# A change to a kernel

A Trainium2 kernel in Tile for eight cores. Each change is traced through the code before it is run; then its result is given, and at the end why.

## The inputs

From the reference program:

~~~python
kernel_name = 'mk_prb_d1_jaxref_r8_7908f4'
~~~

The reference program's inputs, by name, type and shape, before any split over the cores:

~~~text
L0_attn_x: bfloat16 [16, 512, 128]
L0_attn_Wqkv: bfloat16 [384, 128]
L0_attn_Wout: bfloat16 [128, 128]
L0_ffn_Wq: bfloat16 [128, 128]
L0_ffn_Wk_c: bfloat16 [128, 32]
L0_ffn_Wv_c: bfloat16 [128, 32]
L0_ffn_Wk: bfloat16 [32, 128]
L0_ffn_Wv: bfloat16 [32, 128]
L0_ffn_Wo: bfloat16 [128, 128]
L0_ffn_W_shared_in: bfloat16 [128, 512]
L0_ffn_W_shared_out: bfloat16 [256, 128]
L0_ffn_W1_shared: bfloat16 [128, 512]
L0_ffn_W2_experts: bfloat16 [8, 256, 128]
L0_ffn_Wg_gate: bfloat16 [128, 2]
L0_ffn_We_gate: bfloat16 [128, 8]
L0_ffn_group_bias: bfloat16 [2]
L0_ffn_expert_bias: bfloat16 [8]
L0_ffn_norm1_w: bfloat16 [128]
L0_ffn_norm2_w: bfloat16 [128]
~~~

## The kernel

This version passes the check below.

~~~python
import numpy as np
from concourse import mybir
from concourse.masks import make_identity
ACT = mybir.ActivationFunctionType
ALU = mybir.AluOpType
AX = mybir.AxisListType
BF = mybir.dt.bfloat16
F32 = mybir.dt.float32
EPS = 1e-6
SCALE = float(1.0 / np.sqrt(8.0))
SAFE = 64.0
EXP_FLOOR = float(np.exp(-50.0))
def input_shard_spec():
    return {"L0_attn_x": (("core_a", "core_b", "hbm"), None, None)}
def _crow(i):
    return 32 + 8 * i if i < 4 else 8 * (i - 4)
def _tables():
    inv = 1.0 / 10000.0 ** (np.arange(0, 8, 2, dtype=np.float32) / 8)
    ang = np.arange(512, dtype=np.float32)[:, None] * inv[None, :]
    d = (np.arange(128) % 8) // 2
    a = ang[:, d].T.reshape(128, 128, 4).transpose(0, 2, 1).reshape(128, 512)
    rope = np.stack([np.cos(a), np.sin(a)], 1).astype(np.float32)
    p = np.arange(128) % 64
    cf = np.zeros((128, 64), np.float32)
    ones = np.zeros((128, 4, 32), np.float32)
    blk = np.zeros((128, 16), np.float32)
    crA = [_crow(i) for i in range(4)]
    crB = [_crow(i) for i in range(4, 8)]
    for i in range(8):
        cf[p // 8 == i, i] = 1
        cf[p == _crow(i), 8 + i] = 1
    cf[:, 16] = ~np.isin(p, crA)
    cf[:, 17] = ~np.isin(p, crB)
    cf[:, 18] = np.isin(p, crA)
    cf[:, 19] = np.isin(p, crB)
    cf[:, 20] = EXP_FLOOR
    for i in range(4):
        ones[:, i, 8 * i:8 * i + 8] = 1
        for j in range(4):
            cf[:, 32 + 4 * i + j] = j < i
            cf[:, 48 + 4 * i + j] = j > i
    blk[np.arange(128), np.arange(128) // 8] = 1
    return rope, cf, np.concatenate([ones.reshape(128, 128), blk], 1)
def kernel(tc, ins, outs):
    nc = tc.nc
    V, S, T, G = nc.vector, nc.scalar, nc.tensor, nc.gpsimd
    x_d = ins["L0_attn_x"]
    import ml_dtypes
    rope_np, cf_np, cb_np = _tables()
    rope_d = nc.inline_tensor(rope_np.reshape(128, 1024), name="rope_c")
    f32_d = nc.inline_tensor(cf_np, name="f32_c")
    bf_d = nc.inline_tensor(cb_np.astype(ml_dtypes.bfloat16), name="bf_c")
    with tc.sbuf_pool(name="cst", bufs=1) as cst, tc.sbuf_pool(name="wk", bufs=2) as wk, \
            tc.sbuf_pool(name="ep", bufs=8) as ep, \
            tc.psum_pool(name="ps_e", bufs=2) as ps_e, tc.psum_pool(name="ps_a", bufs=1) as ps_a, \
            tc.psum_pool(name="ps_w", bufs=2) as ps_w:
        def wtile(dt=F32, n=512, name="w"):
            t = ps_w.tile([128, 2048 // (2 if dt == BF else 4)], dt, name="wps", tag="w")
            return t
        x_sb = cst.tile([128, 2, 4, 128], BF, name="x_sb")
        for b in range(2):
            nc.sync.dma_start(out=x_sb[:, b], in_=x_d[b].rearrange("(p a) d -> p a d", a=4))
        cf = cst.tile([128, 64], F32, name="cf")
        nc.sync.dma_start(out=cf[:], in_=f32_d[:, :])
        wqkv = cst.tile([128, 3, 128], BF, name="wqkv")
        nc.scalar.dma_start(out=wqkv[:], in_=ins["L0_attn_Wqkv"].rearrange("(a p) d -> p a d", p=128))
        cb = cst.tile([128, 144], BF, name="cb")
        nc.scalar.dma_start(out=cb[:], in_=bf_d[:, :])
        ones_i = cb[:, 0:128].rearrange("p (i k) -> p i k", i=4)
        blk = cb[:, 128:144]
        rope = cst.tile([128, 2, 512], F32, name="rope")
        nc.sync.dma_start(out=rope[:].rearrange("p a t -> p (a t)"), in_=rope_d[:, :])
        def load(name, shape, src, eng=nc.sync):
            t = cst.tile(shape, BF, name=name)
            eng.dma_start(out=t[:], in_=src)
            return t
        wq = load("wq", [128, 128], ins["L0_ffn_Wq"][:, :])
        wkvc = cst.tile([128, 64], BF, name="wkvc")
        nc.sync.dma_start(out=wkvc[:, 0:32], in_=ins["L0_ffn_Wk_c"][:, :])
        nc.scalar.dma_start(out=wkvc[:, 32:64], in_=ins["L0_ffn_Wv_c"][:, :])
        wkv = cst.tile([64, 2, 128], BF, name="wkv")
        G.memset(wkv[:], 0.0)
        nc.sync.dma_start(out=wkv[0:32, 0, :], in_=ins["L0_ffn_Wk"][:, :])
        nc.scalar.dma_start(out=wkv[32:64, 1, :], in_=ins["L0_ffn_Wv"][:, :])
        wo = load("wo", [128, 128], ins["L0_ffn_Wo"][:, :], nc.scalar)
        wout = load("wout", [128, 128], ins["L0_attn_Wout"][:, :], nc.scalar)
        wsi = load("wsi", [128, 512], ins["L0_ffn_W_shared_in"][:, :])
        w1s = load("w1s", [128, 512], ins["L0_ffn_W1_shared"][:, :], nc.scalar)
        wso = load("wso", [128, 2, 128], ins["L0_ffn_W_shared_out"].rearrange("(c p) d -> p c d", p=128))
        w2e = cst.tile([128, 2, 8, 128], BF, name="w2e")
        for c in range(2):
            eng = nc.sync if c == 0 else nc.scalar
            eng.dma_start(out=w2e[:, c], in_=ins["L0_ffn_W2_experts"][:, 128 * c:128 * c + 128, :].rearrange("e p d -> p e d"))
        wg = cst.tile([128, 10], BF, name="wg")
        nc.sync.dma_start(out=wg[:, 0:8], in_=ins["L0_ffn_We_gate"][:, :])
        nc.sync.dma_start(out=wg[:, 8:10], in_=ins["L0_ffn_Wg_gate"][:, :])
        gb = cst.tile([1, 10], BF, name="gb")
        nc.sync.dma_start(out=gb[0:1, 0:8], in_=ins["L0_ffn_expert_bias"].rearrange("(o e) -> o e", o=1))
        nc.sync.dma_start(out=gb[0:1, 8:10], in_=ins["L0_ffn_group_bias"].rearrange("(o e) -> o e", o=1))
        n12 = cst.tile([1, 2, 128], BF, name="n12")
        nc.scalar.dma_start(out=n12[0:1, 0, :], in_=ins["L0_ffn_norm1_w"].rearrange("(o e) -> o e", o=1))
        nc.scalar.dma_start(out=n12[0:1, 1, :], in_=ins["L0_ffn_norm2_w"].rearrange("(o e) -> o e", o=1))
        ident = cst.tile([128, 128], BF, name="ident")
        make_identity(nc, ident[:])
        mhalf = cst.tile([128, 4], F32, name="mhalf")
        G.memset(mhalf[:], -0.5)
        one_r = cst.tile([1, 128], BF, name="one_r")
        G.memset(one_r[:], 1.0)
        vpad = []
        mpad = []
        for k in range(4):
            vp = cst.tile([128, 4, 4, 4, 32], BF, name=f"vpad{k}")
            G.memset(vp[:].rearrange("p a b c d -> p (a b c d)").bitcast(mybir.dt.uint32), 0)
            vpad.append(vp)
        for k in range(4):
            mp = cst.tile([128, 4, 128], BF, name=f"mpad{k}")
            G.memset(mp[:].rearrange("p a b -> p (a b)").bitcast(mybir.dt.uint32), 0)
            mpad.append(mp)
        xnf = cst.tile([128, 2, 4, 128], F32, name="xnf")
        xn = cst.tile([128, 2, 2, 4, 128], BF, name="xn")
        xnT = cst.tile([128, 2, 2, 512], BF, name="xnT")
        def rsqrt_small(out, in_, mul, add):
            t = wk.tile([128, 4], F32, name="rs_t")
            G.tensor_scalar(t[:], in_, scalar1=mul, scalar2=add, op0=ALU.mult, op1=ALU.add)
            G.tensor_tensor(out, t[:], mhalf[:], op=ALU.pow)
        for b in range(2):
            st = wk.tile([128, 4, 6], F32, name="st")
            ag = wk.tile([128, 4, 2], F32, name="ag")
            for a in range(4):
                V.bn_stats(st[:, a, :], x_sb[:, b, a, :])
            for a in range(4):
                V.bn_aggr(ag[:, a, :], st[:, a, :])
            rs = wk.tile([128, 4], F32, name="rs")
            rsqrt_small(rs[:], ag[:, :, 1], 1.0, 1e-5)
            for a in range(4):
                V.tensor_scalar(xn[:, b, 0, a, :], x_sb[:, b, a, :], scalar1=ag[:, a, 0:1], scalar2=rs[:, a:a + 1],
                                op0=ALU.subtract, op1=ALU.mult)
            for a in range(4):
                G.tensor_scalar(xnf[:, b, a, :], x_sb[:, b, a, :], scalar1=ag[:, a, 0:1], scalar2=rs[:, a:a + 1],
                                op0=ALU.subtract, op1=ALU.mult)
            G.tensor_tensor(xn[:, b, 1], xnf[:, b], xn[:, b, 0], op=ALU.subtract)
            for h in range(2):
                tp = wtile(BF)
                for a in range(4):
                    T.transpose(tp[:, 128 * a:128 * a + 128], xn[:, b, h, a, :], ident[:])
                (V.tensor_copy if h == 0 else S.copy)(xnT[:, b, h, :], tp[:, 0:512])
        wT = cst.tile([128, 4, 128], BF, name="wT")
        tp = wtile(BF)
        for a in range(4):
            T.transpose(tp[:, 128 * a:128 * a + 128], wqkv[:, a, :] if a < 3 else wout[:], ident[:])
        V.tensor_copy(wT[:].rearrange("p a b -> p (a b)"), tp[:, 0:512])
        wkvcT = cst.tile([64, 128], BF, name="wkvcT")
        tp = wtile(BF)
        T.transpose(tp[0:64, 0:128], wkvc[:], ident[:])
        V.tensor_copy(wkvcT[:], tp[0:64, 0:128])
        pw = wtile()
        T.matmul(pw[:, 0:256], lhsT=wkvcT[:], rhs=wkv[:].rearrange("p a b -> p (a b)"), start=True, stop=True)
        w2 = cst.tile([128, 7, 128], BF, name="w2")
        V.tensor_copy(w2[:, 2, :], pw[:, 0:128])
        V.tensor_copy(w2[:, 6, :], pw[:, 128:256])
        V.tensor_tensor(w2[:, 4, :], pw[:, 0:128], w2[:, 2, :], op=ALU.subtract)
        G.tensor_copy(w2[:, 0, :], wq[:])
        for s in (0, 2, 4):
            src = w2[:, s, :].rearrange("p (h t) -> p h t", t=2)
            dst = w2[:, s + 1, :].rearrange("p (h t) -> p h t", t=2)
            G.tensor_scalar(dst[:, :, 0:1], src[:, :, 1:2], scalar1=-1.0, scalar2=None, op0=ALU.mult)
            G.tensor_copy(dst[:, :, 1:2], src[:, :, 0:1])
        G.tensor_scalar(wso[:], wso[:], scalar1=0.5, scalar2=None, op0=ALU.mult)
        for c in range(2):
            G.tensor_scalar(w2e[:, c], w2e[:, c], scalar1=0.5, scalar2=None, op0=ALU.mult)
        nb = cst.tile([128, 2, 128], F32, name="nb")
        pn = wtile()
        T.matmul(pn[:, 0:256], lhsT=one_r[:], rhs=n12[:].rearrange("p a b -> p (a b)"), start=True, stop=True)
        V.tensor_copy(nb[:].rearrange("p a b -> p (a b)"), pn[:, 0:256])
        def qkv(at, b):
            hi, lo = xnT[:, b, 0, :], xnT[:, b, 1, :]
            qT = wk.tile([128, 512], BF, name="qT")
            kT = wk.tile([128, 512], BF, name="kT")
            for which, dst in ((0, qT), (1, kT)):
                if at == 0:
                    p = wtile()
                    T.matmul(p[:], lhsT=wT[:, which, :], rhs=hi, start=True, stop=True)
                    S.copy(dst[:], p[:])
                else:
                    tt = []
                    for r in range(2):
                        p = wtile()
                        mm = [(2 * which + r, hi), (2 * which + r, lo)] + ([(4 + r, hi)] if which else [])
                        for n, (wi, xx) in enumerate(mm):
                            T.matmul(p[:], lhsT=w2[:, wi, :], rhs=xx, start=(n == 0), stop=(n == len(mm) - 1))
                        t = wk.tile([128, 512], F32, name=f"rope{r}")
                        V.tensor_tensor(t[:], p[:], rope[:, r, :], op=ALU.mult)
                        tt.append(t)
                    V.tensor_tensor(dst[:], tt[0][:], tt[1][:], op=ALU.add)
            km = cst.tile([128, 8, 512], BF, name=f"km{at}{b}")
            for i in range(8):
                (V if at == 1 and b == 0 else G).tensor_scalar(km[:, i, :], kT[:], scalar1=cf[:, i:i + 1], scalar2=cf[:, 8 + i:9 + i],
                                                               op0=ALU.mult, op1=ALU.add)
            qm = cst.tile([128, 2, 512], BF, name=f"qm{at}{b}")
            for h in range(2):
                (V if at == 1 and b == 0 else G).tensor_scalar(qm[:, h, :], qT[:], scalar1=cf[:, 16 + h:17 + h], scalar2=None, op0=ALU.mult)
            vp = vpad[2 * at + b]
            p = wtile()
            for kc in range(4):
                T.matmul(p[:, 128 * kc:128 * kc + 128], lhsT=xnT[:, b, 0, 128 * kc:128 * kc + 128],
                         rhs=(wT[:, 2, :] if at == 0 else w2[:, 6, :]), start=True, stop=True)
            dst = vp[:].rearrange("p a j i c -> p (a j) (i c)")
            for i in range(4):
                V.tensor_copy(dst[:, :, 40 * i:40 * i + 8], p[:].rearrange("p (a i d) -> p a i d", i=4, d=8)[:, :, i, :])
            return (qT, kT), qm, km, vp
        def rowmax(at, b, qm, km):
            mp = mpad[2 * at + b]
            for i in range(8):
                for qc in range(4):
                    for g in range(2):
                        p = wtile()
                        r = slice(64 * g, 64 * g + 64)
                        T.matmul(p[:], lhsT=qm[r, i // 4, 128 * qc:128 * qc + 128], rhs=km[r, i, :], start=True, stop=True)
                        c = 64 * g + _crow(i)
                        V.tensor_reduce(mp[:, qc, c:c + 1], p[:], op=ALU.max, axis=AX.X, negate=True)
            tp = wtile(BF)
            for qc in range(4):
                T.transpose(tp[:, 128 * qc:128 * qc + 128], mp[:, qc, :], ident[:])
            for h in range(2):
                V.scalar_tensor_tensor(qm[:, h, :], tp[:, 0:512], cf[:, 18 + h:19 + h], qm[:, h, :], op0=ALU.mult, op1=ALU.add)
        def attend(at, b, qm, km, vp):
            num = ps_a.tile([128, 512], F32, name="num")
            den = ps_a.tile([128, 512], F32, name="den")
            for ii in range(4):
                for kc in range(4):
                    es = []
                    for h in range(2):
                        i = ii + 4 * h
                        p = ps_e.tile([128, 2, 512], F32, name="pe")
                        for g in range(2):
                            r = slice(64 * g, 64 * g + 64)
                            T.matmul(p[:, g, :], lhsT=km[r, i, 128 * kc:128 * kc + 128], rhs=qm[r, h, :], start=True, stop=True)
                        e = ep.tile([128, 2, 512], BF, name="e")
                        S.activation(e[:].rearrange("p a b -> p (a b)"), p[:].rearrange("p a b -> p (a b)"), ACT.Exp, scale=SCALE)
                        if at == 0:
                            (V if h else G).tensor_scalar(e[:], e[:], scalar1=cf[:, 20:21], scalar2=None, op0=ALU.max)
                        es.append(e)
                    for dst, isnum in ((num, True), (den, False)):
                        for j in range(4):
                            T.matmul(dst[32 * j:32 * j + 32, :], lhsT=(vp[:, kc, j, ii, :] if isnum else ones_i[:, ii, :]),
                                     rhs=es[j % 2][:, j // 2, :], start=(ii == 0 and kc == 0), stop=(ii == 3 and kc == 3))
            r = wk.tile([128, 512], F32, name="recip")
            if at == 0:
                V.tensor_scalar(r[:], den[:], scalar1=EPS, scalar2=None, op0=ALU.add)
                V.reciprocal(r[:], r[:])
            else:
                V.reciprocal(r[:], den[:])
            oT = wk.tile([128, 512], BF, name="oT")
            V.tensor_tensor(oT[:], num[:], r[:], op=ALU.mult)
            return oT
        def rms_stat(y):
            ms = wk.tile([128, 4], F32, name="ms")
            junk = wk.tile([128, 128], F32, name="junk")
            for a in range(4):
                V.scalar_tensor_tensor(junk[:], y[:, a, :], 1.0, y[:, a, :], op0=ALU.mult, op1=ALU.mult, accum_out=ms[:, a:a + 1])
            rs = wk.tile([128, 4], F32, name="rs2")
            rsqrt_small(rs[:], ms[:], 1.0 / 128.0, EPS)
            return rs
        def ffn(b, oT):
            p = wtile()
            for a in range(4):
                T.matmul(p[:, 128 * a:128 * a + 128], lhsT=oT[:, 128 * a:128 * a + 128], rhs=wo[:], start=True, stop=True)
            y = wk.tile([128, 4, 128], F32, name="y")
            V.tensor_tensor(y[:], p[:].rearrange("p (a d) -> p a d", a=4), xnf[:, b], op=ALU.add)
            rs = rms_stat(y)
            x2f = wk.tile([128, 4, 128], F32, name="x2f")
            x2 = wk.tile([128, 4, 128], BF, name="x2")
            x2l = wk.tile([128, 4, 128], BF, name="x2l")
            for a in range(4):
                V.scalar_tensor_tensor(x2f[:, a, :], y[:, a, :], rs[:, a:a + 1], nb[:, 0, :], op0=ALU.mult, op1=ALU.mult)
            V.tensor_copy(x2[:], x2f[:])
            G.tensor_tensor(x2l[:], x2f[:], x2[:], op=ALU.subtract)
            xts = []
            for n, xx in enumerate((x2, x2l)):
                tp = wtile(BF)
                for a in range(4):
                    T.transpose(tp[:, 128 * a:128 * a + 128], xx[:, a, :], ident[:])
                xt = wk.tile([128, 512], BF, name=f"x2T{n}")
                (V.tensor_copy if n == 0 else S.copy)(xt[:], tp[:, 0:512])
                xts.append(xt)
            x2T, x2lT = xts
            pg = wtile()
            for a in range(4):
                o = pg[:, 16 * a:16 * a + 10]
                T.matmul(o, lhsT=x2T[:, 128 * a:128 * a + 128], rhs=wg[:], start=True, stop=False)
                T.matmul(o, lhsT=x2lT[:, 128 * a:128 * a + 128], rhs=wg[:], start=False, stop=False)
                T.matmul(o, lhsT=one_r[:], rhs=gb[:], start=False, stop=True)
            L = wk.tile([128, 4, 16], F32, name="L")
            V.tensor_copy(L[:, :, 0:10], pg[:, 0:64].rearrange("p (a e) -> p a e", a=4)[:, :, 0:10])
            def sm(n, name):
                return wk.tile([128, 4, n], F32, name=name)
            d, s0, nd, eg, Eg, mx, ex, den = sm(1, "gd"), sm(1, "gs0"), sm(1, "gnd"), sm(1, "geg"), sm(4, "gE"), sm(1, "gmx"), sm(4, "gex"), sm(1, "gden")
            V.tensor_tensor(d[:], L[:, :, 8:9], L[:, :, 9:10], op=ALU.subtract)
            V.tensor_scalar(s0[:], d[:], scalar1=0.0, scalar2=None, op0=ALU.is_ge)
            V.scalar_tensor_tensor(nd[:], d[:], -1.0, d[:], op0=ALU.mult, op1=ALU.min)
            S.activation(eg[:], nd[:], ACT.Exp)
            V.tensor_tensor(Eg[:], L[:, :, 0:4], L[:, :, 4:8], op=ALU.subtract)
            V.tensor_tensor(Eg[:], Eg[:], s0[:].to_broadcast([128, 4, 4]), op=ALU.mult)
            V.tensor_tensor(Eg[:], Eg[:], L[:, :, 4:8], op=ALU.add)
            V.tensor_reduce(mx[:], Eg[:], op=ALU.max, axis=AX.X)
            V.tensor_tensor(Eg[:], Eg[:], mx[:].to_broadcast([128, 4, 4]), op=ALU.subtract)
            S.activation(ex[:], Eg[:], ACT.Exp)
            V.tensor_reduce(den[:], ex[:], op=ALU.add, axis=AX.X)
            V.scalar_tensor_tensor(den[:], eg[:], 1.0, den[:], op0=ALU.add, op1=ALU.mult)
            V.reciprocal(den[:], den[:])
            ge, gt = wk.tile([128, 4, 4, 4], F32, name="gge"), wk.tile([128, 4, 4, 4], F32, name="ggt")
            ej = ex[:].unsqueeze(2).to_broadcast([128, 4, 4, 4])
            ei = ex[:].unsqueeze(3).to_broadcast([128, 4, 4, 4])
            lo = cf[:, 32:48].rearrange("p (i j) -> p i j", i=4).unsqueeze(1).to_broadcast([128, 4, 4, 4])
            up = cf[:, 48:64].rearrange("p (i j) -> p i j", i=4).unsqueeze(1).to_broadcast([128, 4, 4, 4])
            V.tensor_tensor(ge[:], ej, ei, op=ALU.is_ge)
            V.tensor_tensor(gt[:], ej, ei, op=ALU.is_gt)
            V.tensor_tensor(ge[:], ge[:], lo, op=ALU.mult)
            V.tensor_tensor(gt[:], gt[:], up, op=ALU.mult)
            V.tensor_tensor(ge[:], ge[:], gt[:], op=ALU.add)
            rk = sm(4, "grk")
            V.tensor_reduce(rk[:], ge[:], op=ALU.add, axis=AX.X)
            V.scalar_tensor_tensor(ex[:], rk[:], 1.5, ex[:], op0=ALU.is_lt, op1=ALU.mult)
            V.tensor_tensor(ex[:], ex[:], den[:].to_broadcast([128, 4, 4]), op=ALU.mult)
            w8 = sm(8, "gw8")
            V.tensor_tensor(w8[:, :, 0:4], ex[:], s0[:].to_broadcast([128, 4, 4]), op=ALU.mult)
            V.tensor_tensor(w8[:, :, 4:8], ex[:], w8[:, :, 0:4], op=ALU.subtract)
            hT = wk.tile([128, 2, 2, 512], BF, name="hT")
            for s, w in ((0, wsi), (1, w1s)):
                for c in range(2):
                    pa, pb = wtile(), wtile()
                    T.matmul(pa[:], lhsT=w[:, 128 * c:128 * c + 128], rhs=x2T[:], start=True, stop=True)
                    T.matmul(pb[:], lhsT=w[:, 256 + 128 * c:384 + 128 * c], rhs=x2T[:], start=True, stop=True)
                    th = wk.tile([128, 512], F32, name="th")
                    S.activation(th[:], pa[:], ACT.Tanh, scale=0.5)
                    V.scalar_tensor_tensor(th[:], th[:], 1.0, pa[:], op0=ALU.add, op1=ALU.mult)
                    V.tensor_tensor(hT[:, s, c, :], th[:], pb[:], op=ALU.mult)
            f = wk.tile([128, 4, 128], F32, name="f")
            for a in range(4):
                cs = slice(128 * a, 128 * a + 128)
                z = wk.tile([128, 8, 128], BF, name="z")
                for hf in range(2):
                    py = wtile()
                    for c in range(2):
                        T.matmul(py[:], lhsT=hT[:, 1, c, cs], rhs=w2e[:, c, 4 * hf:4 * hf + 4, :].rearrange("p e d -> p (e d)"),
                                 start=(c == 0), stop=(c == 1))
                    V.tensor_tensor(z[:, 4 * hf:4 * hf + 4, :], py[:].rearrange("p (e d) -> p e d", e=4),
                                    w8[:, a, 4 * hf:4 * hf + 4].unsqueeze(2).to_broadcast([128, 4, 128]), op=ALU.mult)
                pf = wtile()
                o = pf[:, 0:128]
                T.matmul(o, lhsT=ident[:], rhs=x2[:, a, :], start=True, stop=False)
                for c in range(2):
                    T.matmul(o, lhsT=hT[:, 0, c, cs], rhs=wso[:, c, :], start=False, stop=False)
                for e in range(8):
                    T.matmul(o, lhsT=ident[:], rhs=z[:, e, :], start=False, stop=(e == 7))
                V.tensor_copy(f[:, a, :], o)
            rs = rms_stat(f)
            res = cst.tile([128, 4, 128], F32, name=f"res{b}")
            for a in range(4):
                V.scalar_tensor_tensor(res[:, a, :], f[:, a, :], rs[:, a:a + 1], nb[:, 1, :], op0=ALU.mult, op1=ALU.mult)
            V.tensor_tensor(res[:], res[:], x_sb[:, b], op=ALU.add)
            return res
        every = cst.tile([128, 2, 8, 512], BF, name="every")
        mine = cst.tile([128, 2, 512], BF, name="mine")
        def finish(b, oT, res):
            p = wtile()
            for a in range(4):
                T.matmul(p[:, 128 * a:128 * a + 128], lhsT=oT[:, 128 * a:128 * a + 128], rhs=wT[:, 3, :], start=True, stop=True)
            V.tensor_tensor(mine[:, b, :], p[:], res[:].rearrange("p a d -> p (a d)"), op=ALU.add)
        q2 = [qkv(1, b) for b in range(2)]
        pn2 = wtile()
        for b in range(2):
            for w in range(2):
                sq = wk.tile([128, 512], BF, name="sq")
                G.tensor_tensor(sq[:], q2[b][0][w][:], q2[b][0][w][:], op=ALU.mult)
                for kc in range(4):
                    o = 16 * (4 * (2 * b + w) + kc)
                    T.matmul(pn2[:, o:o + 16], lhsT=sq[:, 128 * kc:128 * kc + 128], rhs=blk, start=True, stop=True)
        mx2 = cst.tile([128, 1], F32, name="mx2")
        V.tensor_reduce(mx2[:], pn2[:, 0:256], op=ALU.max, axis=AX.X)
        identf = cst.tile([128, 128], F32, name="identf")
        make_identity(nc, identf[:])
        pt2 = wtile()
        T.transpose(pt2[0:1, 0:128], mx2[:], identf[:])
        mx1 = cst.tile([1, 1], F32, name="mx1")
        V.tensor_reduce(mx1[:], pt2[0:1, 0:128], op=ALU.max, axis=AX.X)
        flag = cst.tile([1, 1], mybir.dt.int32, name="flag")
        V.tensor_scalar(flag[:], mx1[:], scalar1=SAFE / SCALE, scalar2=None, op0=ALU.is_le)
        q1 = [qkv(0, b) for b in range(2)]
        safe = nc.values_load(flag[0:1, 0:1], min_val=0, max_val=1)
        with tc.If(safe == 0):
            for b in range(2):
                rowmax(1, b, q2[b][1], q2[b][2])
        res = []
        o2 = attend(1, 0, *q2[0][1:])
        rowmax(0, 0, q1[0][1], q1[0][2])
        o2b = attend(1, 1, *q2[1][1:])
        res.append(ffn(0, o2))
        rowmax(0, 1, q1[1][1], q1[1][2])
        o1 = attend(0, 0, *q1[0][1:])
        res.append(ffn(1, o2b))
        finish(0, o1, res[0])
        o1 = attend(0, 1, *q1[1][1:])
        finish(1, o1, res[1])
        with tc.collective(replica_groups=[list(range(8))], shared_outs=[every[:]], sems=1) as cc:
            (recv,) = cc.sems
            inc = 0
            for b in range(2):
                inc += cc.remote_dma_broadcast_einops(every[:, b], mine[:, b], remote_sem=recv, repeat="R p f -> S p R f")
            cc.wait_inc(recv, inc, acquire=[every[:]])
        od = outs[0].rearrange("(r b) (p a) d -> p b r (a d)", b=2, a=4)
        for b in range(2):
            (nc.sync if b == 0 else nc.scalar).dma_start(out=od[:, b], in_=every[:, b])
~~~

## The check

Each version is built for the chip and then run in the instruction-level simulator with its race detector on. The run must end, and the outputs must be finite and agree with the reference within bounds. A version can fail by a data race, a semaphore race, a deadlock, NaN or inf, wrong values, a read of memory that it has not written, or a refusal by the build. The simulator fills memory that was never written with NaN and refuses most reads of bytes that still belong to an earlier tile. Tile gives a tile its slot at its first write; tiles of one tag take their slots in the order in which the code first writes them, while other ready work may be reordered; a deadlock over slots is found when the kernel is built.

## Change 1, to the kernel above

~~~diff
--- before.py
+++ after.py
@@ -1,5 +1,6 @@
 import numpy as np
 from concourse import mybir
+from concourse.libnrt import PhysicalAddress, get_dma_mask_from_physical, logical_to_physical_core_id
 from concourse.masks import make_identity
 ACT = mybir.ActivationFunctionType
 ALU = mybir.AluOpType
@@ -367,6 +368,22 @@
             for a in range(4):
                 T.matmul(p[:, 128 * a:128 * a + 128], lhsT=oT[:, 128 * a:128 * a + 128], rhs=wT[:, 3, :], start=True, stop=True)
             V.tensor_tensor(mine[:, b, :], p[:], res[:].rearrange("p a d -> p (a d)"), op=ALU.add)
+        def send(cc, b):
+            n = None
+            for arm in tc.SwitchCoreId([mybir.EngineType.Pool], n=128):
+                rank = arm.logical % 8
+                if rank == 0:
+                    if b == 0:
+                        cc.wait_entry_barrier(synchronizes=[every[:]])
+                    G.dma_start(out=every[:, b, 0, :], in_=mine[:, b, :])
+                    me = arm.pa.phys
+                    total = sum(bin(get_dma_mask_from_physical(logical_to_physical_core_id(arm.logical + r), me)).count("1")
+                                for r in range(1, 8))
+                    cc.wait_inc(cc.sems[b], total, acquire=[every[:, b]])
+                else:
+                    to = PhysicalAddress.from_phys(logical_to_physical_core_id(arm.logical - rank))
+                    cc.remote_dma(every[:, b, rank, :], mine[:, b, :], remote_sem=cc.sems[b], pid=to.pnc, routing_id=to.rid,
+                                  dma_engine_mask=get_dma_mask_from_physical(arm.pa.phys, to.phys))
         q2 = [qkv(1, b) for b in range(2)]
         pn2 = wtile()
         for b in range(2):
@@ -402,12 +419,9 @@
         finish(0, o1, res[0])
         o1 = attend(0, 1, *q1[1][1:])
         finish(1, o1, res[1])
-        with tc.collective(replica_groups=[list(range(8))], shared_outs=[every[:]], sems=1) as cc:
-            (recv,) = cc.sems
-            inc = 0
+        with tc.collective(replica_groups=[list(range(8))], shared_outs=[every[:]], sems=2) as cc:
             for b in range(2):
-                inc += cc.remote_dma_broadcast_einops(every[:, b], mine[:, b], remote_sem=recv, repeat="R p f -> S p R f")
-            cc.wait_inc(recv, inc, acquire=[every[:]])
+                send(cc, b)
         od = outs[0].rearrange("(r b) (p a) d -> p b r (a d)", b=2, a=4)
         for b in range(2):
             (nc.sync if b == 0 else nc.scalar).dma_start(out=od[:, b], in_=every[:, b])
~~~

### Trace

1. The diff, in order.
 - Import hunk: adds `PhysicalAddress`, `get_dma_mask_from_physical`, `logical_to_physical_core_id`. These are host-side names only.
 - `send(cc, b)` hunk: a switch over 128 core ids on Pool. The arm with `rank == 0` gets an entry-barrier wait (b = 0 only), a local DMA into `every[:, b, 0, :]`, and a wait on `cc.sems[b]`. Every other arm gets one remote DMA from `mine[:, b, :]` to `every[:, b, rank, :]` on one target core.
 - Collective hunk: `sems=1` becomes `sems=2`. The two broadcasts and the single `cc.wait_inc(recv, inc, acquire=[every[:]])` go away, and two calls of `send` replace them.
 - No pool tag, PSUM bank or tile shape changes. The closing `od` loop is untouched.

2. Shapes and indices. `every` is [128, 2, 8, 512] BF, so `every[:, b, rank, :]` is [128, 512]. `mine` is [128, 2, 512], so `mine[:, b, :]` is also [128, 512] BF. Rank 0 writes index 0; ranks 1 to 7 write indices 1 to 7. The removed form `"R p f -> S p R f"` put the sender's rank on the same axis, so the slot numbering agrees. Both sides are bf16, so no cast is asked of the DMA. The local DMA goes SBUF to SBUF from Pool, with no PSUM operand, and the Trainium skill's bar on PSUM access by DMA and GpSimd is not touched. This step finds legal operands.

3. Target address by hand. For `arm.logical` = 0, rank is 0. For 3, rank is 3 and `arm.logical - rank` is 0, so `to` is core 0. For 127, rank is 7 and the target is 120, the head of its own group of eight. With a group on cores 0 to 7, all seven senders address core 0 and no other core. `128 % 8 == 0`, so no group is cut short.

4. Is the awaited count equal to what arrives? The receiver sums `get_dma_mask_from_physical(logical_to_physical_core_id(arm.logical + r), me)` over r = 1..7, counting mask bits. Sender r uses `get_dma_mask_from_physical(arm.pa.phys, to.phys)`. The source is the sender's physical id and the destination is the receiver's in both, in the same argument order, so the masks match one for one. The total is right if a remote DMA raises the remote semaphore by one per engine in its mask. The skill describes each participating engine posting its own +1 for an ordinary DMA; the body of `cc.remote_dma` is not printed, so that unit remains undecided.

5. Can increments of one half satisfy the other half's wait? The old code summed both halves onto one semaphore and waited once. Now half 0 uses `cc.sems[0]` and half 1 uses `cc.sems[1]`, each with its own total. A fast sender's b = 1 increments cannot lift `cc.sems[0]`. The semaphore split is what keeps the two waits separate.

6. The removed waits. On the old path each core waited for all arrivals with `acquire=[every[:]]` before the `od` reads. On rank 0 that becomes two waits, acquiring `every[:, 0]` and `every[:, 1]`, which together cover every byte. The local write `G.dma_start(out=every[:, b, 0, :], ...)` is an ordinary traced tile write, and the later `od` DMA that reads it is a RAW dependency for which Tile generates the wait. Rank 0 thus reads eight slots of each half after eight writers. On ranks 1 to 7 there is no wait at all after the change; step 9 follows that.

7. Could a remote write reach rank 0 before rank 0 has entered? The sender arms carry no explicit `wait_entry_barrier`; the removed broadcast carried none either, while rank 0, which issues no remote DMA, has one for b = 0. Whether `cc.remote_dma` includes the barrier is in lines not printed. As for damage, `every` is a `bufs=1` tile of `cst` under its own name, and nothing on rank 0 uses those bytes before the collective. Nothing printed shows a clash.

8. Does `mine` hold its data at the send? `finish(0, o1, res[0])` writes `mine[:, 0, :]` and `finish(1, o1, res[1])` writes `mine[:, 1, :]`, both before the collective block. The DMA read on Pool after the VectorE write is a traced dependency. Both halves have their producer.

9. Who writes `every` on ranks 1 to 7? On rank 3 the selected arm is the `else` branch:
 - b = 0 runs `cc.remote_dma(every[:, 0, 3, :], mine[:, 0, :], ... pid=to.pnc, routing_id=to.rid, ...)` with `to` = core 0.
 - b = 1 does the same with `every[:, 1, 3, :]`.
 - Both land in core 0's SBUF. No arm on any rank targets core 3, and the local copy sits only under `if rank == 0`.
 The full list of writers of core 3's own `every` is therefore empty: there is no memset and no earlier use, only the `cst.tile` declaration.

10. Who reads it there? After the collective, outside any switch, the code runs `(nc.sync if b == 0 else nc.scalar).dma_start(out=od[:, b], in_=every[:, b])`. All ranks execute it. On rank 3 this reads 128 × 2 × 8 × 512 bf16 elements, 16 KiB per partition, none of them written. Previously each core received all eight slots through the broadcast, so this read was supplied everywhere. Now it is supplied on core 0 only.

11. Is there a line that closes this? Guarding the store by rank would, but the store has no guard. A harness that looks only at core 0's output could leave the other seven unseen; no such rule is printed. The check states that a read of memory not written is a failure, and that outputs must be finite. The bytes are NaN-filled, so even if the copy itself runs, the output tensors of seven cores are NaN throughout. The read is met before any output comparison.

12. Weighing. Rank 0's gather holds in indices, masks and semaphore separation; the unit of a remote increment and the sender-side barrier rest on unprinted code. The unwritten `every` on ranks 1 to 7 is certain on every schedule, since it depends only on which arm runs. The forecast is a read of never-written memory by the final `od` DMAs on ranks 1 to 7, with NaN in their outputs as the consequence. The main way it could pass is that only core 0's result is judged and the copy of unwritten bytes goes unreported.

Verdict before the run: it reads memory that it has not written, or goes out of bounds (chance of passing: 36 in 100).

### Result

The version read memory that it had not written, or went out of bounds.

~~~text
concourse.bass_interp.WorkerFailure: Worker process crashed during simulation: 6 (exit code 1), 7 (exit code 1)
Worker 6 raised RuntimeError: Attempt to read data for sbuf tensor every_283 (id: 49) accessed memory that's uninitialized
(The other workers' errors are in this exception's `raised`, and on stderr.)
~~~

## Why change 1 failed

Another version passed the same check. Against the failing version:

~~~diff
--- before.py
+++ after.py
@@ -363,6 +363,7 @@
             return res
         every = cst.tile([128, 2, 8, 512], BF, name="every")
         mine = cst.tile([128, 2, 512], BF, name="mine")
+        G.memset(every[:].rearrange("p a b c -> p (a b c)").bitcast(mybir.dt.uint32), 0)
         def finish(b, oT, res):
             p = wtile()
             for a in range(4):
~~~

`send` turns an all-to-all exchange into a gather on one core. In the arms with `rank != 0`, the only transfer is `cc.remote_dma(every[:, b, rank, :], mine[:, b, :], ...)`, addressed to core `arm.logical - rank`. The local `G.dma_start(out=every[:, b, 0, :], ...)` and the announced counts stand under `if rank == 0`. On ranks 1 to 7 nothing writes their own `every`.

The closing loop has no rank guard, so every core runs `dma_start(out=od[:, b], in_=every[:, b])`. On those seven cores it reads never-written bytes, hence "sbuf tensor every_283 ... accessed memory that's uninitialized" on worker 6. Worker 7 crashed too, but its own error is not printed. Which rank worker 6 is, the message does not say.

The same loop was safe in the original kernel, where each core's `every` received all eight slots by broadcast. The deciding rule, that unwritten memory may as a rule not be read, comes from the check's statement and the message.

The added `G.memset(every[:]...)` gives every byte a writer. It supplies zeros, not the gathered result, so on ranks 1 to 7 it only silences the check; that the check does not compare those outputs is likely, since that version passed. Not run on a chip: there the failing version's copy would put whatever bytes the SBUF held into seven outputs, and whether anyone uses them is not printed.

The trace in hindsight. The forecast was right. Steps 9 and 10 decided it: the list of writers of `every` on ranks 1 to 7 is empty, while the `od` loop runs on every rank.

Step 12 is false in "with NaN in their outputs as the consequence": the simulator refused the read itself, so no NaN output was reached.

Step 6 is false in "On ranks 1 to 7 there is no wait at all after the change". The `od` reads stand after the join of the arms, where a reader waits for the largest count announced in any arm, and the join raises the semaphore to that count in the arms that announced less. On ranks 1 to 7 that wait passes without a byte of `every` having arrived, so the read is still of unwritten memory.

Steps 4 and 7 rested on the unprinted body of `cc.remote_dma`. The passing version uses the identical `send`, so in the simulator the announced totals were met and no race at entry was reported. Step 12's doubt, whether an unwritten read goes unreported, is settled by the message. Whether only core 0's output is judged stays an inference from the passing version's zeros.

To carry over. When a broadcast to all cores is replaced by a gather to one, list the writers of the receive buffer on each other core and check whether a store outside the rank switch still reads it there.
